# Spike-coded tokens through a top-2 mixture-of-experts feed-forward layer

A Trainium2 kernel in Tile, and a series of changes to it. Each change is traced through the code, then its result is given.

`sparse` treats 2048 tokens as 16 blocks of 128, forms running states with matmuls in the `wide` banks, and picks the few rows that need work in two halves, `chain(0, ...)` and `chain(1, ...)`. Each chain gathers up to two rows of `w1r` per slot into `w1g` by indirect DMA from GpSimd, while hooks passed as `between` issue other work into the chain's gaps. Units in `order` then add the two rows, apply Gelu on ScalarE, transpose on TensorE, multiply by `w2_sb`, and `give` returns the sums to token order through `back`. Eight PSUM tiles of 2 KiB (`wide`, `mid`, `small`) fill the eight banks, with small results cut from the top of a bank by `few`. Dependencies between engines follow the code order of reads and writes to each tile, from which semaphore waits are generated.

## The inputs

The reference program's inputs, by name, type and shape:

~~~text
x: float32 [32, 64, 256]
cond_1024: float32 [32, 256]
L0_ffn_router_w: float32 [8, 256]
L0_ffn_w1: float32 [8, 256, 1024]
L0_ffn_w2: float32 [8, 1024, 256]
~~~

## The kernel

This version passes the check below. Parts that the changes do not touch are left out, as marked.

~~~python
from contextlib import ExitStack
import concourse.bass as bass
import concourse.tile as tile
from concourse import mybir
from concourse._compat import with_exitstack
from concourse.ap import dram_disjoint_views
from concourse.masks import make_identity, make_upper_triangular
F32 = mybir.dt.float32
BF16 = mybir.dt.bfloat16
I32 = mybir.dt.int32
U32 = mybir.dt.uint32
AF = mybir.ActivationFunctionType
ALU = mybir.AluOpType
AX = mybir.AxisListType
PSUM = bass.MemoryType.PSUM
DT = 0.001
INV_DT = 999.99995
TINY = 2.0**-126
CAP_FACTOR = 1.25
def tiles_at_most(N, E, K):
    return (K * N + E * 127) // 128
@with_exitstack
# ... lines 23 to 31 left out
):
    nc = tc.nc
    P = 128
    B, T, H = x.shape
    E, _, FF = w1.shape
    N = B * T
    NB = N // P
    HC = H // P
    FC = FF // P
    WE = HC * FF
    assert WE == FC * H
    of = out.rearrange("b t h -> (b t) h")
    const = ctx.enter_context(tc.tile_pool(name="const", bufs=1))
    wpool = ctx.enter_context(tc.tile_pool(name="weights", bufs=1))
    dram = ctx.enter_context(tc.tile_pool(name="dram", bufs=1, space=bass.MemoryType.DRAM))
    cond_sb = const.tile([B, H], F32, name="cond_sb")
    nc.scalar.dma_start(cond_sb, cond)
    x_sb = const.tile([P, NB, H], F32, name="x_sb")
# ... lines 50 to 52 left out
    rw_sb = const.tile([E, H], F32, name="rw_sb")
    nc.scalar.dma_start(rw_sb, router_w)
    w2_sb = wpool.tile([P, E * WE], F32, name="w2_sb")
# ... lines 56 to 65 left out
    spk_dram = dram.tile([N, H], F32, name="spk_dram")
    y_dram = dram.tile([tiles_at_most(N, E, 2) * P, H], F32, name="y_dram")
    shape = (B, T, H, E, FF)
    bad_i = const.tile([P, 1], I32, name="bad_i")
# ... lines 70 to 78 left out
SB = 32
RE = 32
@with_exitstack
def sparse(ctx, tc, xf, x_sb, cond_sb, rw_sb, w1r, w2_sb, out, bad_i, shape):
    nc = tc.nc
    P = 128
    B, T, H, E, FF = shape
    K = 2
    N = B * T
    NB = N // P
    HC = H // P
    FC = FF // P
    WE = HC * FF
    CAP = max(1, int(CAP_FACTOR * N / E * K))
    JT = NB * SB // P
    BT = NB // JT
    W = 2
    JW = JT // W
    BW = NB // W
    D = P // RE
    Q = E // D
    FAR = 4096.0
    assert E * H <= FAR
    FEW = 2.0**100
    UP = 128.0
    TOP = 512.0
    sc = ctx.enter_context(tc.tile_pool(name="sc", bufs=1))
# ... lines 106 to 110 left out
    warm = sc.tile([P, 4], F32, name="warm")
    nc.vector.memset(warm, 0.0)
    nc.scalar.activation(warm, warm, AF.Sqrt)
    zero = sc.tile([P, 1], F32, name="zero")
    nc.vector.memset(zero, 0.0)
    busy = sc.tile([P, 512], BF16, name="busy")
    nc.vector.memset(busy, 0.0)
    selc = sc.tile([3 * B, B], BF16, name="selc")
    selt = sc.tile([3 * B, B, T], BF16, name="selt")
    nc.gpsimd.memset(selc, 0.0)
    def diagonal(ap, base, value):
        nc.gpsimd.affine_select(
            out=ap,
            in_=ap,
            compare_op=ALU.not_equal,
            fill=value,
            base=base,
            pattern=[[-1, ap.shape[1]]],
            channel_multiplier=1,
        )
    def iota(out, pattern, base=0, channel_multiplier=0):
        nc.gpsimd.iota(
            out,
            pattern=pattern,
            base=base,
            channel_multiplier=channel_multiplier,
            allow_small_or_imprecise_dtypes=True,
        )
    for c in range(3):
        diagonal(selc[c * B : (c + 1) * B, :], 0, 1.0)
    trib = sc.tile([P, P], F32, name="trib")
# ... lines 142 to 147 left out
    hid = sc.tile([P, HC], I32, name="hid")
    nc.gpsimd.iota(hid, pattern=[[P, HC]], base=0, channel_multiplier=1)
    hsq = sc.tile([P, HC], I32, name="hsq")
    hlo = sc.tile([P, HC], I32, name="hlo")
    hhi = sc.tile([P, HC], I32, name="hhi")
    nc.gpsimd.tensor_tensor(hsq, hid, hid, ALU.mult)
    C = E + 2
    rwc = sc.tile([P, HC, 3, C + 2], BF16, name="rwc")
    dm = sc.tile([P, P], BF16, name="dm")
# ... lines 157 to 161 left out
    tri = sc.tile([P, P], BF16, name="tri")
    make_upper_triangular(nc, tri)
    tri_up = sc.tile([P, P], BF16, name="tri_up")
    tri_next = sc.tile([P, P], BF16, name="tri_next")
# ... lines 166 to 173 left out
    iota_s = sc.tile([P, SB, BT], BF16, name="iota_s")
    iota(iota_s, [[1, SB], [0, BT]], base=1 + int(UP))
    ident = sc.tile([P, P], F32, name="ident")
    make_identity(nc, ident)
    turn_r = sc.tile([P, SB, BT], F32, name="turn_r")
    iota(turn_r, [[1, SB], [SB, BT]])
    block_r = sc.tile([1, SB, BT], F32, name="block_r")
    iota(block_r, [[0, SB], [1, BT]])
    one = sc.tile([1, 1], F32, name="one")
# ... lines 183 to 186 left out
    bias = sc.tile([P, C], BF16, name="bias")
    nc.gpsimd.memset(bias, 0.0)
    nc.gpsimd.memset(bias[0:1, E : E + 2], FEW)
    ones = sc.tile([P, P], BF16, name="ones")
    nc.gpsimd.memset(ones, 1.0)
    turn = sc.tile([P, 2], F32, name="turn")
    trs = sc.tile([P, P], BF16, name="trs")
    top = sc.tile([P, P], BF16, name="top")
    nc.gpsimd.memset(top, 0.0)
    diagonal(top, 0, TOP)
    iota_r = sc.tile([P, RE, JW], F32, name="iota_r")
    iota(iota_r, [[1, RE], [0, JW]], base=1 + int(TOP))
    info = sc.tile([P, JT, 4], BF16, name="info")
    nc.gpsimd.memset(info[:, :, 2], 1.0)
    w1_row = sc.tile([P, Q, 2], F32, name="w1_row")
    for d in range(D):
        iota(w1_row[d * RE : (d + 1) * RE], [[D * H, Q], [int(FAR), 2]], base=d * H)
    rwt = sc.tile([P, HC, E], F32, name="rwt")
    rtmp = sc.tile([P, HC, E], F32, name="rtmp")
    def pieces(eng, out3, of, tmp):
        eng.tensor_copy(out3[0], of)
        eng.tensor_tensor(tmp, of, out3[0], ALU.subtract)
        eng.tensor_copy(out3[1], tmp)
        eng.tensor_tensor(tmp, tmp, out3[1], ALU.subtract)
        eng.tensor_copy(out3[2], tmp)
    def bc(ap, n):
        return ap.unsqueeze(2).to_broadcast([P, ap.shape[1], n])
    gp = ctx.enter_context(tc.tile_pool(name="gp", bufs=1))
    w1g = gp.tile([P, W, Q, 2, FF], F32, name="w1g")
    def clear(w, q):
        nc.scalar.copy(w1g[:, w, q, 1, :], zero[:, 0:1].to_broadcast([P, FF]))
    big = ctx.enter_context(tc.tile_pool(name="big", bufs=1))
    work = ctx.enter_context(tc.tile_pool(name="work", bufs=6))
    fw = ctx.enter_context(tc.tile_pool(name="fw", bufs=2))
    psum = ctx.enter_context(tc.tile_pool(name="psum", bufs=1, space=PSUM))
    wide = [psum.tile([P, 512], F32, name=f"wide{i}") for i in range(4)]
    mid = [psum.tile([P, 512], F32, name=f"mid{i}") for i in range(2)]
    small = [psum.tile([P, 512], F32, name=f"small{w}") for w in range(W)]
    used = {}
    def few(bank, cols):
        used[id(bank)] = used.get(id(bank), 0) + cols
        return bank[:, 512 - used[id(bank)] : 512 - used[id(bank)] + cols]
    tell = nc.tensor.matmul
    spun = [0]
    def spin(n, cols=512):
        for _ in range(n):
            spun[0] += 1
            nc.tensor.matmul(wide[spun[0] % 2][:, :cols], busy[:, :P], busy[:, :cols], start=True, stop=True)
    con = big.tile([3 * B, H], BF16, name="con")
    ctmp = big.tile([B, H], F32, name="ctmp")
    ge = big.tile([P, NB, H], BF16, name="ge")
    sums = big.tile([P, NB], BF16, name="sums")
    nb = P // T
    def state(i):
        return wide[i % 4][:, :H]
    rels = [None] * NB
    def steps(i, n=1):
        rel = work.tile([P, n, H], F32, name=f"rel{n}")
        nc.scalar.activation(rel, x_sb[:, i : i + n, :], AF.Relu, scale=DT)
        for r in range(n):
            rels[i + r] = rel[:, r, :]
    def summed_up(i):
        nc.tensor.matmul(state(i), trib, rels[i], start=True, stop=False)
    def begun(i):
        nc.tensor.matmul(
            state(i),
            selt[:, i * nb : (i + 1) * nb, :].rearrange("p b t -> p (b t)"),
            con,
            start=False,
            stop=True,
        )
    def floor(i):
        nc.vector.tensor_scalar(
            ge[:, i, :], state(i), 1.0, None, ALU.is_ge, ALU.add, accum_out=sums[:, i : i + 1]
        )
    sel = big.tile([P, JT, SB, BT], BF16, name="sel")
    nxt = big.tile([P, JT, SB, BT], BF16, name="nxt")
    seld = big.tile([P, JT, SB, BT], BF16, name="seld")
    spt = big.tile([P, JT, HC, P], BF16, name="spt")
    best = big.tile([P, JT, 8], F32, name="best")
    oh = big.tile([P, W, E, JW], BF16, name="oh")
    valid = big.tile([P, JT], BF16, name="valid")
    sq = big.tile([P, JT], F32, name="sq")
    root = big.tile([P, JT], F32, name="root")
    gap = big.tile([P, JT], F32, name="gap")
    rk_w, lg_w, tok_w = [None] * W, [None] * W, [None] * W
    NH = 3
    cum = [None] * NH
    hit = [big.tile([P, Q, D, RE, JW], BF16, name=f"hit{n}") for n in range(NH)]
    more = big.tile([P, E, JW], BF16, name="more")
    most = big.tile([P, JW], F32, name="most")
    over = big.tile([P, JW], BF16, name="over")
    far = big.tile([P, W, Q], F32, name="far")
    idx = [
        [[big.tile([P, 1], U32, name=f"idx{w}{q}{k}") for k in range(2)] for q in range(Q)] for w in range(W)
    ]
    def slots_to_rows(n, q, j):
        return hit[n][:, q, :, :, j].rearrange("p d r -> p (d r)")
    def tiles(n):
        return range(JW) if n < 2 else range(JW, JT)
    members = ((0,), (1, 2))
    def strike(n, q):
        nc.vector.tensor_tensor(
            hit[n][:, q],
            cum[n][:, q * D : (q + 1) * D, :].unsqueeze(2).to_broadcast([P, D, RE, JW]),
            iota_r.unsqueeze(1).to_broadcast([P, D, RE, JW]),
            ALU.is_equal,
        )
    def chain(w, between):
# ... lines 296 to 299 left out
        live = big.tile([P, BW], BF16, name=f"live{w}")
# ... lines 301 to 387 left out
        if w:
            strike(members[w][0], 0)
        nc.vector.tensor_tensor(info[:, js, 1], s1, info[:, js, 0], ALU.subtract)
        ri = few(mid[1], Q * 4).rearrange("p (q c) -> p q c", c=4)
        want = [(n, j) for n in members[w] for j in range(JW)]
        for q in range(Q):
            for s in (slice(0, 1), slice(1, 4)):
                for n, j in want:
                    tell(
                        ri[:, q, s],
                        slots_to_rows(n, q, j),
# ... lines 399 to 412 left out
            for k in range(2):
                nc.gpsimd.indirect_dma_start(
                    out=w1g[:, w, q, k, :],
                    out_offset=None,
                    in_=w1r,
                    in_offset=bass.IndirectOffsetOnAxis(ap=idx[w][q][k], axis=0),
                    bounds_check=E * H - 1,
                    oob_is_err=False,
                )
            between(f"rows{q}")
    place = sc.tile([P, 1], BF16, name="place")
    iota(place, [[1, 1]], channel_multiplier=1)
    blk_j = sc.tile([P, JT], F32, name="blk_j")
    iota(blk_j, [[BT, JT]])
    iota_p = sc.tile([P, P], BF16, name="iota_p")
    iota(iota_p, [[1, P]], base=1)
    iota_o = sc.tile([P, P], F32, name="iota_o")
    iota(iota_o, [[1, P]], base=1)
    own = sc.tile([P, D], F32, name="own")
# ... lines 432 to 434 left out
    what = sc.tile([P, JT, 3], BF16, name="what")
    nc.gpsimd.memset(what[:, :, 2], 1.0)
    xlim = sc.tile([P, 1], F32, name="xlim")
    nc.gpsimd.memset(xlim, -0.9 / (T * DT))
    flag = sc.tile([P, 10], BF16, name="flag")
    nc.gpsimd.memset(flag, 0.0)
    blk = sc.tile([P, JT], F32, name="blk")
    tok1 = sc.tile([P, JT], F32, name="tok1")
    spin(6)
    pieces(nc.vector, [con[c * B : (c + 1) * B, :] for c in range(3)], cond_sb, ctmp)
    for i, n in ((0, 1), (1, 1), (2, 1), (3, 1), (4, 1), (5, 1), (6, 1), (7, 1)):
        steps(i, n)
    for i in range(3):
        summed_up(i)
    for i in range(3):
        begun(i)
        floor(i)
    for i in range(3, BW):
        summed_up(i)
        begun(i)
        floor(i)
# ... lines 456 to 458 left out
        if i == 5:
            nc.vector.tensor_copy(rwc[:, :, 0, C + 1], hhi)
            nc.vector.tensor_copy(rwc[:, :, 1, C + 1], hlo)
    clear(0, 0)
    tp = few(small[1], HC * E).rearrange("p (c e) -> p c e", e=E)
    for c in range(HC):
        nc.tensor.transpose(tp[:, c, :], rw_sb[:, c * P : (c + 1) * P], ident[:E, :E])
    steps(8, 2)
    nc.scalar.activation(rwt, tp, AF.Copy, scale=INV_DT)
    steps(10, 2)
    pieces(nc.gpsimd, [rwc[:, :, c, :E] for c in range(3)], rwt, rtmp)
    def second_states(at):
        if at == "live":
            tb = few(small[1], 2)
            tell(tb[:, 0:1], turn_r[0:1].rearrange("p s q -> p (s q)"), one, start=True, stop=True)
            tell(tb[:, 1:2], block_r.rearrange("p s q -> p (s q)"), one, start=True, stop=True)
            nc.scalar.copy(turn, tb)
            clear(0, 1)
            nc.gpsimd.tensor_scalar(trs, turn_r.rearrange("p s q -> p (s q)"), turn[:, 0:1], None, ALU.is_ge)
            nc.gpsimd.tensor_scalar(blk, blk_j, turn[:, 1:2], None, ALU.add)
            nc.gpsimd.tensor_copy(what[:, :, 1], blk)
            nc.gpsimd.tensor_scalar(tok1, blk, float(P), 1.0, ALU.mult, ALU.add)
            for i in (12, 14):
                steps(i, 2)
            summed_up(8)
        if at == "ranks":
            begun(8)
            summed_up(9)
            begun(9)
        if at == "spikes":
            floor(8)
            summed_up(10)
            begun(10)
        if at == "logits":
            summed_up(11)
            begun(11)
        if at == "places":
            summed_up(12)
            begun(12)
        if at == "rows0":
            floor(9)
        if at == "rows1":
            for i in range(10, NB):
                floor(i)
                if i + 3 < NB:
                    summed_up(i + 3)
                    begun(i + 3)
    def others(at):
        if at == "live":
            nc.vector.tensor_reduce(most, cum[0].rearrange("p e j -> p j e"), AX.X, ALU.max)
            nc.vector.tensor_scalar(over, most, TOP + RE, None, ALU.is_gt)
            nc.vector.tensor_tensor(more, oh[:, 0], over.unsqueeze(1).to_broadcast([P, E, JW]), ALU.mult)
        if at in ("ranks", "spikes", "logits", "places"):
            spin(1, 256)
    chain(0, second_states)
    clear(1, 0)
    clear(1, 1)
    chain(1, others)
    nc.scalar.activation(warm, zero[:, 0:1].to_broadcast([P, 4]), AF.Exp)
    spin(8)
    for w in range(W):
        js = slice(w * JW, (w + 1) * JW)
        nc.vector.tensor_tensor(gap[:, js], best[:, js, 1], best[:, js, 0], ALU.subtract)
        nc.vector.tensor_scalar(valid[:, js], lg_w[w][:, :, E], 0.0, None, ALU.is_lt)
        tok_w[w] = few(small[w], JW)
        for j in range(JW):
            tell(
                tok_w[w][:, j : j + 1],
                sel[:, w * JW + j].rearrange("p s q -> p (s q)"),
                place,
                start=True,
                stop=True,
            )
    g0 = big.tile([P, JT], F32, name="g0")
    g1 = big.tile([P, JT], F32, name="g1")
    nc.scalar.activation(g1, gap, AF.Exp)
    nc.scalar.activation(warm, zero[:, 0:1].to_broadcast([P, 4]), AF.Gelu)
    member = [big.tile([P, JW], BF16, name="member0"), big.tile([P, JT], BF16, name="member1")]
    spot = [big.tile([P, JW], BF16, name="spot0"), big.tile([P, JT], BF16, name="spot1")]
    nc.vector.tensor_tensor(member[0], valid[:, :JW], over, ALU.subtract)
    nc.vector.tensor_copy(member[1][:, :JW], over)
    nc.vector.tensor_copy(member[1][:, JW:], valid[:, JW:])
    at = [None] * W
    for w in range(W):
        n = (w + 1) * JW
        at[w] = few(small[w], n)
        tell(at[w], tri, member[w], start=True, stop=False)
        for j in range(n - 1):
            tell(
                at[w][:, j + 1 :],
                ones,
                member[w][:, j : j + 1].to_broadcast([P, n - 1 - j]),
                start=False,
                stop=j == n - 2,
            )
    ohk = big.tile([P, K, JT, E], BF16, name="ohk")
    for w in range(W):
        js = slice(w * JW, (w + 1) * JW)
        nc.vector.tensor_tensor(ohk[:, 0, js], lg_w[w][:, :, :E], bc(best[:, js, 0], E), ALU.is_equal)
    ohj = [oh[:, w].rearrange("p e j -> p j e") for w in range(W)]
    for w in range(W):
        js = slice(w * JW, (w + 1) * JW)
        nc.vector.tensor_tensor(ohk[:, 0, js], ohk[:, 0, js], ohj[w], ALU.mult)
    for w in range(W):
        js = slice(w * JW, (w + 1) * JW)
        nc.vector.tensor_tensor(ohk[:, 1, js], ohj[w], ohk[:, 0, js], ALU.subtract)
    cc = big.tile([P, K, JT], BF16, name="cc")
    for k in range(K):
        nc.vector.tensor_tensor(cc[:, k, :], ohk[:, k, :, k], valid, ALU.subtract)
    cp = few(small[0], K * JT).rearrange("p (k j) -> p k j", k=K)
    tell(cp.rearrange("p k j -> p (k j)"), trs, cc.rearrange("p k j -> p (k j)"), start=True, stop=False)
    for j in range(JT - 1):
        tell(cp[:, :, j + 1 :], ones, bc(cc[:, :, j], JT - 1 - j), start=False, stop=j == JT - 2)
    for w in range(W):
        nc.vector.tensor_tensor(spot[w], at[w], member[w], ALU.mult)
        js = slice(w * JW, (w + 1) * JW)
        nc.vector.tensor_copy(what[:, js, 0], tok_w[w])
    nc.vector.tensor_scalar(g0, g1, 1.0, None, ALU.add)
    nc.vector.tensor_tensor(tok1, tok1, what[:, :, 0], ALU.add)
    nc.vector.reciprocal(g0, g0)
    pos = big.tile([P, K, JT], F32, name="pos")
    nc.vector.tensor_tensor(pos, cp, tok1.unsqueeze(1).to_broadcast([P, K, JT]), ALU.add)
    nc.vector.tensor_tensor(g1, g1, g0, ALU.mult)
    g = big.tile([P, K, JT, E], F32, name="g")
    gsum = big.tile([P, JT, E], F32, name="gsum")
    gpc = big.tile([P, JT, E, 3], BF16, name="gpc")
    def gated():
        for k, gk in enumerate((g0, g1)):
            nc.vector.tensor_tensor(g[:, k], ohk[:, k], bc(gk, E), ALU.mult)
        for k in range(K):
            nc.vector.scalar_tensor_tensor(
                g[:, k, :, k], pos[:, k, :], float(CAP), g[:, k, :, k], ALU.is_le, ALU.mult
            )
        nc.vector.tensor_tensor(gsum, g[:, 0], g[:, 1], ALU.add)
        pieces(nc.vector, [gpc[:, :, :, c] for c in range(3)], gsum, g[:, 0])
    gate = big.tile([P, W, Q], F32, name="gate")
    back = big.tile([P, W, Q, P], F32, name="back")
    gr_w, ro_w = [None] * W, [None] * W
    def returns(w):
        gr = few(small[w], Q * D * 3).rearrange("p (q d c) -> p q d c", d=D, c=3)
        ro = few(small[w], Q)
        gr_w[w], ro_w[w] = gr, ro
        want = [(n, j) for n in members[w] for j in range(JW)]
        for q in range(Q):
            for n, j in want:
                tell(
                    gr[:, q].rearrange("p d c -> p (d c)"),
                    slots_to_rows(n, q, j),
                    gpc[:, tiles(n)[j], q * D : (q + 1) * D, :].rearrange("p d c -> p (d c)"),
                    start=(n, j) == want[0],
                    stop=(n, j) == want[-1],
                )
            for n, j in want:
                t = tiles(n)[j]
                tell(
                    ro[:, q : q + 1],
                    slots_to_rows(n, q, j),
                    spot[w][:, t : t + 1],
                    start=(n, j) == want[0],
                    stop=(n, j) == want[-1],
                )
    def returned(w):
        gd = big.tile([P, Q, D], F32, name=f"gd{w}")
        nc.vector.tensor_reduce(gd, gr_w[w], AX.X, ALU.add)
        ros = big.tile([P, Q], F32, name=f"ros{w}")
        nc.vector.tensor_copy(ros, ro_w[w])
        nc.vector.tensor_tensor(gd, gd, own.unsqueeze(1).to_broadcast([P, Q, D]), ALU.mult)
        nc.vector.tensor_reduce(gate[:, w, :], gd, AX.X, ALU.add)
        for q in range(Q):
            nc.vector.tensor_scalar(
                back[:, w, q, :], iota_o, ros[:, q : q + 1], gate[:, w, q : q + 1], ALU.is_equal, ALU.mult
            )
    xg = big.tile([P, W, H], F32, name="xg")
    idx_x = [big.tile([P, 1], U32, name=f"idx_x{w}") for w in range(W)]
    idx_s = [big.tile([P, 1], U32, name=f"idx_s{w}") for w in range(W)]
    def tokens(w):
        n = (w + 1) * JW
        onto = big.tile([P, n, P], BF16, name=f"onto{w}")
        nc.vector.tensor_tensor(onto, bc(spot[w], P), iota_p.unsqueeze(1).to_broadcast([P, n, P]), ALU.is_equal)
        to_ps = few(small[w], 3)
        for j in range(n):
            tell(to_ps, onto[:, j, :], what[:, j, :], start=j == 0, stop=j == n - 1)
        return to_ps
    def tokens_x(w, to_ps):
        to = big.tile([P, 3], F32, name=f"to{w}")
        nc.vector.tensor_copy(to, to_ps)
        tk = big.tile([P, 1], F32, name=f"tk{w}")
        nc.vector.scalar_tensor_tensor(tk, to[:, 1:2], float(P), to[:, 0:1], ALU.mult, ALU.add)
        nc.vector.tensor_copy(idx_x[w], tk)
        none = big.tile([P, 1], F32, name=f"none{w}")
        nc.vector.tensor_scalar(none, to[:, 2:3], -2.0 * N, 2.0 * N, ALU.mult, ALU.add)
        nc.vector.tensor_tensor(idx_s[w], tk, none, ALU.add)
        nc.gpsimd.indirect_dma_start(
            out=xg[:, w, :],
            out_offset=None,
            in_=xf,
            in_offset=bass.IndirectOffsetOnAxis(ap=idx_x[w], axis=0),
            bounds_check=N - 1,
            oob_is_err=False,
        )
    worst = big.tile([P, 10], F32, name="worst")
    xhigh = big.tile([P, W * Q], F32, name="xhigh")
    def check(n, op, value, col, parts=P):
        nc.vector.tensor_scalar(
            flag[:parts, n : n + 1], worst[:parts, col : col + 1], value, None, op
        )
    def checks():
        nc.vector.tensor_reduce(worst[:B, 0:1], cond_sb, AX.X, ALU.max)
        nc.vector.tensor_reduce(worst[:B, 1:2], cond_sb, AX.X, ALU.min)
        check(0, ALU.is_ge, 1.0, 0, B)
        check(1, ALU.is_lt, 0.0, 1, B)
        many = big.tile([P, 8], F32, name="many")
        for w in range(W):
            nc.vector.tensor_reduce(many[:, w : w + 1], lg_w[w][:, :, E], AX.X, ALU.min)
            nc.vector.tensor_reduce(many[:, 4 + w : 5 + w], spot[w], AX.X, ALU.max)
            nc.vector.tensor_reduce(many[:, 6 + w : 7 + w], rk_w[w][:, 0], AX.XY, ALU.max)
        for n in (1, 2):
# ... lines 676 to 680 left out
        nc.vector.tensor_reduce(worst[:, 4:5], many[:, 0:2], AX.X, ALU.min)
        check(4, ALU.is_lt, -4.0 * FEW, 4)
        nc.vector.tensor_reduce(worst[:, 5:6], many[:, 2:4], AX.X, ALU.max)
        check(5, ALU.is_gt, TOP + RE, 5)
        red = big.tile([P, W, JW], F32, name="red")
        for w in range(W):
            nc.vector.tensor_reduce(red[:, w], ohj[w], AX.X, ALU.add)
        flat = red.rearrange("p w j -> p (w j)")
        nc.vector.scalar_tensor_tensor(flat, valid, -float(K), flat, ALU.mult, ALU.add)
        nc.vector.tensor_tensor(flat, flat, flat, ALU.mult)
        nc.vector.tensor_reduce(worst[:, 6:7], flat, AX.X, ALU.max)
        check(6, ALU.is_gt, 0.5, 6)
        nc.vector.tensor_reduce(worst[:, 7:8], gap, AX.X, ALU.min)
        check(7, ALU.is_lt, -60.0, 7)
    order = [(w, q) for q in range(Q) for w in range(W)]
    hs, hts, ys = {}, {}, {}
    def add_rows(u, s):
        w, q = order[u]
        g = w1g[:, w, q]
        nc.vector.tensor_tensor(g[:, 0, s], g[:, 0, s], g[:, 1, s], ALU.add)
    def hidden(u, s):
        w, q = order[u]
        if u not in hs:
            hs[u] = fw.tile([P, FF], F32, name="h")
        nc.scalar.activation(hs[u][:, s], w1g[:, w, q, 0, s], AF.Gelu, scale=INV_DT)
    def turn_rows(u, cs):
        if u not in hts:
            hts[u] = fw.tile([P, FC, P], F32, name="ht")
        for c in cs:
            nc.tensor.transpose(
                wide[c // 4][:, c % 4 * P : (c % 4 + 1) * P], hs[u][:, c * P : (c + 1) * P], ident
            )
    def turned(copy, u, cs):
        lo, hi = cs[0], cs[-1] + 1
        copy(
            hts[u][:, lo:hi, :].rearrange("p c s -> p (c s)"),
            wide[lo // 4][:, lo % 4 * P : (lo % 4 + hi - lo) * P],
        )
    def second(u, cs):
        w, q = order[u]
        ys[u] = wide[2 + u % 2][:, :H]
        for c in cs:
            for d in range(D):
                at = (q * D + d) * WE + c * H
                nc.tensor.matmul(
                    ys[u][d * RE : (d + 1) * RE, :],
                    hts[u][:, c, d * RE : (d + 1) * RE],
                    w2_sb[:, at : at + H],
                    start=(c == 0),
                    stop=(c == FC - 1),
                )
    def taken(u):
        y = fw.tile([P, H], F32, name="y")
        nc.vector.tensor_copy(y, ys[u])
        ys[u] = y
    def look(u):
        n = NB // (W * Q)
        junk = fw.tile([P, n * H], BF16, name="junk")
        nc.scalar.activation(
            junk,
            x_sb[:, u * n : (u + 1) * n, :].rearrange("p i h -> p (i h)"),
            AF.Relu,
            bias=xlim,
            accum_out=xhigh[:, u : u + 1],
        )
    views = [v.rearrange("b t h -> (b t) h") for v in dram_disjoint_views(out, W)]
    def give(u):
        w, q = order[u]
        total = mid[w][:, :H]
        nc.tensor.matmul(total, back[:, w, q, :], ys[u], start=(q == 0), stop=(q == Q - 1))
        if q == Q - 1:
            o = fw.tile([P, H], F32, name="o")
            nc.vector.tensor_tensor(o, total, xg[:, w, :], ALU.add)
            nc.gpsimd.indirect_dma_start(
                out=views[w],
                out_offset=bass.IndirectOffsetOnAxis(ap=idx_s[w], axis=0),
                in_=o,
                in_offset=None,
                bounds_check=N - 1,
                oob_is_err=False,
            )
    def quarter(n):
        return slice(n * FF // 4, (n + 1) * FF // 4)
    def half(n):
        return slice(n * FF // 2, (n + 1) * FF // 2)
    for n in range(3):
        add_rows(0, quarter(n))
        hidden(0, quarter(n))
        turn_rows(0, (2 * n, 2 * n + 1))
        if n == 1:
            turned(nc.vector.tensor_copy, 0, (0, 1))
    add_rows(0, quarter(3))
    hidden(0, quarter(3))
    second(0, (0, 1))
    turn_rows(0, (6, 7))
    turned(nc.vector.tensor_copy, 0, (2, 3))
    turned(nc.scalar.copy, 0, (4, 5))
    turned(nc.scalar.copy, 0, (6, 7))
    second(0, (2, 3, 4, 5, 6, 7))
    gated()
# ... lines 781 to 786 left out
    for w in range(W):
        returned(w)
    def turn_all(u):
        turn_rows(u, range(4))
        turn_rows(u, range(4, 8))
        turned(nc.vector.tensor_copy, u, range(4))
        turned(nc.scalar.copy, u, range(4, 8))
    turn_all(1)
    to_ps = [tokens(w) for w in range(W)]
# ... lines 796 to 798 left out
    for u in range(1, last + 1):
        second(u, range(FC // 2))
        give(u - 1)
        look(u - 1)
# ... lines 803 to 812 left out
        if u < last:
            turn_all(u + 1)
        second(u, range(FC // 2, FC))
        if u == last:
            bad_ps = few(small[0], 10)
            tell(bad_ps, ones, flag, start=True, stop=True)
        taken(u)
    give(last)
    nbad = big.tile([P, 1], F32, name="nbad")
# ... lines 822 to 824 left out
def general(ctx, tc, x_sb, cond_sb, rw_sb, w1, w2_sb, out, spk_dram, y_dram, shape):
    nc = tc.nc
    P = 128
    B, T, H, E, FF = shape
    K = 2
    N = B * T
    NB = N // P
    HC = H // P
    FC = FF // P
    WE = HC * FF
    CAP = max(1, int(CAP_FACTOR * N / E * K))
    NT = tiles_at_most(N, E, K)
    MAXT = -(-min(K * CAP, N) // P)
    GB = 4
    NG = NB // GB
    BG = GB * P // T
    of = out.rearrange("b t h -> (b t) h").rearrange("(i p) h -> p i h", p=P)
    gc = ctx.enter_context(tc.tile_pool(name="gc", bufs=1))
    w1_sb = gc.tile([P, E * WE], F32, name="w1_sb")
# ... lines 844 to 848 left out
    ident = gc.tile([P, P], F32, name="ident")
    make_identity(nc, ident)
    tri = gc.tile([P, P], F32, name="tri")
    make_upper_triangular(nc, tri)
    trib = gc.tile([P, P], F32, name="trib")
# ... lines 854 to 856 left out
    ones = gc.tile([P, P], F32, name="ones")
    nc.gpsimd.memset(ones, 1.0)
    def iota_f(name, shape, pattern, base=0, channel_multiplier=0):
        t_i = gc.tile(shape, I32, name=name + "_i")
        nc.gpsimd.iota(t_i, pattern=pattern, base=base, channel_multiplier=channel_multiplier)
        t_f = gc.tile(shape, F32, name=name)
        nc.vector.tensor_copy(t_f, t_i)
        return t_f
    iota_p = iota_f("iota_p", [P, P], [[1, P]])
    iota_t = iota_f("iota_t", [P, NT], [[1, NT]])
# ... lines 867 to 869 left out
    slot_u = gc.tile([P, K, NB], U32, name="slot_u")
    gate = gc.tile([P, K, NB], F32, name="gate")
    idx_u = gc.tile([P, NT], U32, name="idx_u")
    off_i = gc.tile([P, NT], I32, name="off_i")
    with ExitStack() as s1:
        big = s1.enter_context(tc.tile_pool(name="big", bufs=1))
        work = s1.enter_context(tc.tile_pool(name="work", bufs=2))
        ps_c = s1.enter_context(tc.tile_pool(name="ps_c", bufs=2, space=PSUM))
        ps_t = s1.enter_context(tc.tile_pool(name="ps_t", bufs=2, space=PSUM))
        ps_1 = s1.enter_context(tc.tile_pool(name="ps_1", bufs=1, space=PSUM))
        initT = big.tile([P, HC, B], F32, name="initT")
        rwT = big.tile([P, HC, E], F32, name="rwT")
        for c in range(HC):
            tp = ps_t.tile([P, 512], F32, tag="tp", name=f"tpi{c}")
            nc.tensor.transpose(tp[:, :B], cond_sb[:B, c * P : (c + 1) * P], ident[:B, :B])
            nc.vector.tensor_copy(initT[:, c, :], tp[:, :B])
            tp = ps_t.tile([P, 512], F32, tag="tp", name=f"tpr{c}")
            nc.tensor.transpose(tp[:, :E], rw_sb[:, c * P : (c + 1) * P], ident[:E, :E])
            nc.vector.tensor_copy(rwT[:, c, :], tp[:, :E])
        lg_ps = ps_1.tile([P, NB, E], F32, name="lg_ps")
        for g in range(NG):
            rates = work.tile([P, GB, H], F32, name="rates")
# ... lines 892 to 894 left out
            spk = work.tile([P, HC, GB * P], F32, name="spk")
            for c in range(HC):
                cs = ps_c.tile([P, BG, T], F32, name="cs")
# ... lines 898 to 907 left out
                acc = work.tile([P, BG, T + 1], F32, name="acc")
                nc.vector.tensor_copy(acc[:, :, 0:1], ini)
                nc.vector.tensor_tensor(acc[:, :, 1:], cs, ini.to_broadcast([P, BG, T]), ALU.add)
                rnd = work.tile([P, BG, T + 1], I32, name="rnd")
                nc.vector.tensor_copy(rnd, acc)
                above = work.tile([P, BG, T + 1], F32, name="above")
# ... lines 914 to 923 left out
            spt = work.tile([P, GB, H], F32, name="spt")
            for i in range(GB):
# ... lines 926 to 933 left out
                tp = ps_t.tile([P, 512], F32, tag="tp", name=f"tps{g}_{i}")
# ... lines 935 to 941 left out
            )
        def bc(ap, n):
            return ap.unsqueeze(2).to_broadcast([P, ap.shape[1], n])
        pr = big.tile([P, NB, E], F32, name="pr")
        red = big.tile([P, NB], F32, name="red")
# ... lines 947 to 954 left out
        oh = big.tile([P, K, NB, E], F32, name="oh")
        top = big.tile([P, K, NB], F32, name="top")
        tmp = big.tile([P, NB, E], F32, name="tmp")
# ... lines 958 to 971 left out
        cum_ps = ps_1.tile([P, K * NB * E], F32, name="cum_ps")
        nc.tensor.matmul(cum_ps, tri, ohf, start=True, stop=True)
        tot_ps = ps_1.tile([P, K, NB, E], F32, name="tot_ps")
# ... lines 975 to 977 left out
        tot = big.tile([P, K, NB, E], F32, name="tot")
# ... lines 979 to 981 left out
        while d < NB:
            nxt = big.tile([P, K, NB, E], F32, name=f"sums{d}")
# ... lines 984 to 987 left out
        pos = big.tile([P, K, NB, E], F32, name="pos")
# ... lines 989 to 992 left out
        place = big.tile([P, K * NB], F32, name="place")
        nc.vector.tensor_reduce(place, pos.rearrange("p k b e -> p (k b) e"), AX.X, ALU.add)
        keep = big.tile([P, K * NB], F32, name="keep")
# ... lines 996 to 999 left out
        kept = big.tile([P, K, E], F32, name="kept")
        nc.vector.tensor_scalar(kept, sums[:, :, NB - 1, :], float(CAP), None, ALU.min)
        rows = big.tile([P, E], F32, name="rows")
        nc.vector.tensor_tensor(rows, kept[:, 0, :], kept[:, 1, :], ALU.add)
        over = big.tile([P, E, MAXT], F32, name="over")
# ... lines 1005 to 1007 left out
        ntile = big.tile([P, E], F32, name="ntile")
# ... lines 1009 to 1011 left out
        while d < E:
            nxt = big.tile([P, E], F32, name=f"ends{d}")
# ... lines 1014 to 1016 left out
        base = big.tile([P, K, E], F32, name="base")
# ... lines 1018 to 1020 left out
        past = big.tile([P, NT, E], F32, name="past")
# ... lines 1022 to 1024 left out
        texp = big.tile([P, NT], F32, name="texp")
# ... lines 1026 to 1031 left out
        slot = big.tile([P, K * NB], F32, name="slot")
# ... lines 1033 to 1037 left out
        part_i = big.tile([P, K * NB], I32, name="part_i")
        nc.vector.tensor_scalar(part_i, slot_f.bitcast(I32), P - 1, None, ALU.bitwise_and)
        part = big.tile([P, K * NB], F32, name="part")
        nc.vector.tensor_copy(part, part_i)
        tl = big.tile([P, K * NB], F32, name="tl")
# ... lines 1043 to 1046 left out
        hit = big.tile([P, K * NB, NT], F32, name="hit")
# ... lines 1048 to 1050 left out
        idx_ps = ps_1.tile([P, NT], F32, name="idx_ps")
        for j in range(K * NB):
            i = j % NB
            sel = work.tile([P, P], F32, name="sel")
# ... lines 1055 to 1061 left out
    with ExitStack() as s2:
        xp = s2.enter_context(tc.tile_pool(name="xp", bufs=4))
        hp = s2.enter_context(tc.tile_pool(name="hp", bufs=2))
        yp = s2.enter_context(tc.tile_pool(name="yp", bufs=3))
        ps_x = s2.enter_context(tc.tile_pool(name="ps_x", bufs=1, space=PSUM))
        ps_h = s2.enter_context(tc.tile_pool(name="ps_h", bufs=3, space=PSUM))
        ps_ht = s2.enter_context(tc.tile_pool(name="ps_ht", bufs=2, space=PSUM))
        ps_y = s2.enter_context(tc.tile_pool(name="ps_y", bufs=2, space=PSUM))
        def first(t):
            xg = xp.tile([P, H], F32, name="xg")
# ... lines 1072 to 1084 left out
            xt_ps = ps_x.tile([P, HC, P], F32, name="xt_ps")
            for c in range(HC):
                nc.tensor.transpose(xt_ps[:, c, :], xg[:, c * P : (c + 1) * P], ident)
            xt = xp.tile([P, HC, P], F32, name="xt")
            nc.vector.tensor_copy(xt, xt_ps)
            h = hp.tile([P, FF], F32, name="h")
            for f in range(FF // 512):
                h_ps = ps_h.tile([P, 512], F32, name="h_ps")
# ... lines 1093 to 1102 left out
        def second(t, off, h):
            ht = hp.tile([P, FC, P], F32, name="ht")
            for f in range(FF // 512):
                ht_ps = ps_ht.tile([P, 4, P], F32, name="ht_ps")
                for j in range(4):
                    fc = 4 * f + j
                    nc.tensor.transpose(ht_ps[:, j, :], h[:, fc * P : (fc + 1) * P], ident)
                nc.vector.tensor_copy(ht[:, 4 * f : 4 * f + 4, :], ht_ps)
            y_ps = ps_y.tile([P, H], F32, name="y_ps")
            for fc in range(FC):
                nc.tensor.matmul(
                    y_ps,
                    ht[:, fc, :],
                    w2_sb[:, bass.ds(off + fc * H, H)],
                    start=(fc == 0),
                    stop=(fc == FC - 1),
                )
            y = yp.tile([P, H], F32, name="y")
            nc.scalar.copy(y, y_ps)
            nc.sync.dma_start(y_dram[t * P : (t + 1) * P, :], y)
# ... lines 1123 to 1129 left out
    with tc.tile_pool(name="op", bufs=4) as op:
        for i in range(NB):
            acc = x_sb[:, i, :]
            for k in range(K):
                yk = op.tile([P, H], F32, tag=f"yk{k}", name=f"yk{k}_{i}")
# ... lines 1135 to 1140 left out
                res = op.tile([P, H], F32, tag=f"res{k}", name=f"res{k}_{i}")
# ... lines 1142 to 1146 left out
_INS = ["x", "cond_1024", "L0_ffn_router_w", "L0_ffn_w1", "L0_ffn_w2"]
_OUTS = [((32, 64, 256), "float32")]
def kernel(**inputs):
# ... lines 1150 to 1156 left out
    for name in _INS:
        a = _np.ascontiguousarray(inputs[name])
        arrays[f"in_{name}_dram"] = a
        args.append(nc.dram_tensor(f"in_{name}_dram", a.shape, _mybir.dt.from_np(a.dtype), kind="ExternalInput").ap())
    for i, (shape, dtype) in enumerate(_OUTS):
        dt = _mybir.dt.from_np(_np.dtype(dtype))
        args.append(nc.dram_tensor(f"out_{i}_dram", shape, dt, kind="ExternalOutput").ap())
# ... lines 1164 to 1169 left out
~~~

## The check

Each version is built for the chip and then run in the instruction-level simulator with its race detector on. The run must end, and the outputs must be finite and agree with the reference within bounds. A version can fail by a data race (a PSUM bank conflict among them), a semaphore race, a deadlock, NaN or inf, wrong values, a read of memory that it has not written, or a refusal by the build. The simulator fills memory that was never written with NaN and refuses most reads of bytes that still belong to an earlier tile. Tile gives a tile its slot at its first write; tiles of one tag take their slots in the order in which the code first writes them, while other ready work may be reordered; a deadlock over slots is found when the kernel is built.

## Change 1, to the kernel above

~~~diff
--- before.py
+++ after.py
@@ -469,19 +469,18 @@
     pieces(nc.gpsimd, [rwc[:, :, c, :E] for c in range(3)], rwt, rtmp)
     def second_states(at):
         if at == "live":
+            summed_up(8)
+        if at == "ranks":
             tb = few(small[1], 2)
             tell(tb[:, 0:1], turn_r[0:1].rearrange("p s q -> p (s q)"), one, start=True, stop=True)
             tell(tb[:, 1:2], block_r.rearrange("p s q -> p (s q)"), one, start=True, stop=True)
             nc.scalar.copy(turn, tb)
-            clear(0, 1)
             nc.gpsimd.tensor_scalar(trs, turn_r.rearrange("p s q -> p (s q)"), turn[:, 0:1], None, ALU.is_ge)
             nc.gpsimd.tensor_scalar(blk, blk_j, turn[:, 1:2], None, ALU.add)
             nc.gpsimd.tensor_copy(what[:, :, 1], blk)
             nc.gpsimd.tensor_scalar(tok1, blk, float(P), 1.0, ALU.mult, ALU.add)
             for i in (12, 14):
                 steps(i, 2)
-            summed_up(8)
-        if at == "ranks":
             begun(8)
             summed_up(9)
             begun(9)
@@ -493,6 +492,7 @@
             summed_up(11)
             begun(11)
         if at == "places":
+            clear(0, 1)
             summed_up(12)
             begun(12)
         if at == "rows0":
@@ -503,6 +503,17 @@
                 if i + 3 < NB:
                     summed_up(i + 3)
                     begun(i + 3)
+    g0 = big.tile([P, JT], F32, name="g0")
+    g1 = big.tile([P, JT], F32, name="g1")
+    ohk = big.tile([P, K, JT, E], BF16, name="ohk")
+    ohj = [oh[:, w].rearrange("p e j -> p j e") for w in range(W)]
+    def choices(w):
+        js = slice(w * JW, (w + 1) * JW)
+        nc.vector.tensor_tensor(gap[:, js], best[:, js, 1], best[:, js, 0], ALU.subtract)
+        nc.vector.tensor_scalar(valid[:, js], lg_w[w][:, :, E], 0.0, None, ALU.is_lt)
+        nc.vector.tensor_tensor(ohk[:, 0, js], lg_w[w][:, :, :E], bc(best[:, js, 0], E), ALU.is_equal)
+        nc.vector.tensor_tensor(ohk[:, 0, js], ohk[:, 0, js], ohj[w], ALU.mult)
+        nc.vector.tensor_tensor(ohk[:, 1, js], ohj[w], ohk[:, 0, js], ALU.subtract)
     def others(at):
         if at == "live":
             nc.vector.tensor_reduce(most, cum[0].rearrange("p e j -> p j e"), AX.X, ALU.max)
@@ -510,16 +521,15 @@
             nc.vector.tensor_tensor(more, oh[:, 0], over.unsqueeze(1).to_broadcast([P, E, JW]), ALU.mult)
         if at in ("ranks", "spikes", "logits", "places"):
             spin(1, 256)
+        if at == "spikes":
+            choices(0)
     chain(0, second_states)
     clear(1, 0)
     clear(1, 1)
     chain(1, others)
     nc.scalar.activation(warm, zero[:, 0:1].to_broadcast([P, 4]), AF.Exp)
-    spin(8)
+    spin(2)
     for w in range(W):
-        js = slice(w * JW, (w + 1) * JW)
-        nc.vector.tensor_tensor(gap[:, js], best[:, js, 1], best[:, js, 0], ALU.subtract)
-        nc.vector.tensor_scalar(valid[:, js], lg_w[w][:, :, E], 0.0, None, ALU.is_lt)
         tok_w[w] = few(small[w], JW)
         for j in range(JW):
             tell(
@@ -529,15 +539,22 @@
                 start=True,
                 stop=True,
             )
-    g0 = big.tile([P, JT], F32, name="g0")
-    g1 = big.tile([P, JT], F32, name="g1")
+    spin(2)
+    choices(1)
     nc.scalar.activation(g1, gap, AF.Exp)
     nc.scalar.activation(warm, zero[:, 0:1].to_broadcast([P, 4]), AF.Gelu)
+    cc = big.tile([P, K, JT], BF16, name="cc")
+    for k in range(K):
+        nc.vector.tensor_tensor(cc[:, k, :], ohk[:, k, :, k], valid, ALU.subtract)
     member = [big.tile([P, JW], BF16, name="member0"), big.tile([P, JT], BF16, name="member1")]
     spot = [big.tile([P, JW], BF16, name="spot0"), big.tile([P, JT], BF16, name="spot1")]
     nc.vector.tensor_tensor(member[0], valid[:, :JW], over, ALU.subtract)
     nc.vector.tensor_copy(member[1][:, :JW], over)
     nc.vector.tensor_copy(member[1][:, JW:], valid[:, JW:])
+    cp = few(small[0], K * JT).rearrange("p (k j) -> p k j", k=K)
+    tell(cp.rearrange("p k j -> p (k j)"), trs, cc.rearrange("p k j -> p (k j)"), start=True, stop=False)
+    for j in range(JT - 1):
+        tell(cp[:, :, j + 1 :], ones, bc(cc[:, :, j], JT - 1 - j), start=False, stop=j == JT - 2)
     at = [None] * W
     for w in range(W):
         n = (w + 1) * JW
@@ -551,38 +568,22 @@
                 start=False,
                 stop=j == n - 2,
             )
-    ohk = big.tile([P, K, JT, E], BF16, name="ohk")
-    for w in range(W):
-        js = slice(w * JW, (w + 1) * JW)
-        nc.vector.tensor_tensor(ohk[:, 0, js], lg_w[w][:, :, :E], bc(best[:, js, 0], E), ALU.is_equal)
-    ohj = [oh[:, w].rearrange("p e j -> p j e") for w in range(W)]
-    for w in range(W):
-        js = slice(w * JW, (w + 1) * JW)
-        nc.vector.tensor_tensor(ohk[:, 0, js], ohk[:, 0, js], ohj[w], ALU.mult)
-    for w in range(W):
-        js = slice(w * JW, (w + 1) * JW)
-        nc.vector.tensor_tensor(ohk[:, 1, js], ohj[w], ohk[:, 0, js], ALU.subtract)
-    cc = big.tile([P, K, JT], BF16, name="cc")
-    for k in range(K):
-        nc.vector.tensor_tensor(cc[:, k, :], ohk[:, k, :, k], valid, ALU.subtract)
-    cp = few(small[0], K * JT).rearrange("p (k j) -> p k j", k=K)
-    tell(cp.rearrange("p k j -> p (k j)"), trs, cc.rearrange("p k j -> p (k j)"), start=True, stop=False)
-    for j in range(JT - 1):
-        tell(cp[:, :, j + 1 :], ones, bc(cc[:, :, j], JT - 1 - j), start=False, stop=j == JT - 2)
-    for w in range(W):
-        nc.vector.tensor_tensor(spot[w], at[w], member[w], ALU.mult)
-        js = slice(w * JW, (w + 1) * JW)
-        nc.vector.tensor_copy(what[:, js, 0], tok_w[w])
-    nc.vector.tensor_scalar(g0, g1, 1.0, None, ALU.add)
-    nc.vector.tensor_tensor(tok1, tok1, what[:, :, 0], ALU.add)
-    nc.vector.reciprocal(g0, g0)
+    spin(4)
     pos = big.tile([P, K, JT], F32, name="pos")
     nc.vector.tensor_tensor(pos, cp, tok1.unsqueeze(1).to_broadcast([P, K, JT]), ALU.add)
-    nc.vector.tensor_tensor(g1, g1, g0, ALU.mult)
     g = big.tile([P, K, JT, E], F32, name="g")
     gsum = big.tile([P, JT, E], F32, name="gsum")
     gpc = big.tile([P, JT, E, 3], BF16, name="gpc")
     def gated():
+        for w in range(W):
+            nc.vector.tensor_tensor(spot[w], at[w], member[w], ALU.mult)
+            js = slice(w * JW, (w + 1) * JW)
+            nc.vector.tensor_copy(what[:, js, 0], tok_w[w])
+        nc.vector.tensor_scalar(g0, g1, 1.0, None, ALU.add)
+        nc.vector.tensor_tensor(tok1, tok1, what[:, :, 0], ALU.add)
+        nc.vector.reciprocal(g0, g0)
+        nc.vector.tensor_tensor(pos, cp, tok1.unsqueeze(1).to_broadcast([P, K, JT]), ALU.add)
+        nc.vector.tensor_tensor(g1, g1, g0, ALU.mult)
         for k, gk in enumerate((g0, g1)):
             nc.vector.tensor_tensor(g[:, k], ohk[:, k], bc(gk, E), ALU.mult)
         for k in range(K):
~~~

The change moves the `turn` block and `clear(0, 1)` to later hooks of `chain(0, ...)`, groups the choice arithmetic into `choices(w)`, reorders the `cp` matmuls, and moves the `spot`, `what`, `g0`, `g1` and `tok1` updates into `gated`. Two things are to be checked: whether `clear(0, 1)` precedes the gather into `w1g[:, 0, 1, 1, :]`, and whether the `pos` that `gated` compares with `CAP` includes the updated `tok1`.

`clear(0, 1)` is a ScalarE copy of zeros into `w1g[:, 0, 1, 1, :]`. The indirect DMA of the first chain with `q` 1 and `k` 1 writes the same block, and `oob_is_err=False` with `bounds_check=E * H - 1` makes it skip rows with a larger index. These DMA lines close the body of `for q in range(Q):` in `chain`, and only `between(f"rows{q}")` follows them. The `places` hook is therefore traced ahead of this gather, and the write-after-write dependency makes the DMA wait for the zeros. Skipped rows hold zero.

`pos` is written twice. The first write, below `spin(4)`, uses `tok1` while it still holds `blk` times 128 plus 1. `gated` copies both halves of `tok_w` into `what[:, js, 0]`, adds `what[:, :, 0]` to `tok1`, and rewrites all K * JT = 8 columns of `pos` before `scalar_tensor_tensor` compares them with `CAP`. The early value has no reader, and `returns` and `tokens`, which read `spot` and `what`, are called below `gated()`. In the same function `g0` becomes `g1` plus 1, then its reciprocal, and then scales `g1` once.

Verdict: it passes the check.

Result: the version passed the check.

## Change 2, on top of change 1

~~~diff
--- before.py
+++ after.py
@@ -492,7 +492,6 @@
             summed_up(11)
             begun(11)
         if at == "places":
-            clear(0, 1)
             summed_up(12)
             begun(12)
         if at == "rows0":
@@ -571,6 +570,7 @@
     spin(4)
     pos = big.tile([P, K, JT], F32, name="pos")
     nc.vector.tensor_tensor(pos, cp, tok1.unsqueeze(1).to_broadcast([P, K, JT]), ALU.add)
+    nc.vector.tensor_tensor(g1, g1, g0, ALU.mult)
     g = big.tile([P, K, JT, E], F32, name="g")
     gsum = big.tile([P, JT, E], F32, name="gsum")
     gpc = big.tile([P, JT, E, 3], BF16, name="gpc")
@@ -785,14 +785,14 @@
         add_rows(1, half(n))
         hidden(1, half(n))
     taken(0)
-    for w in range(W):
-        returned(w)
+    returned(0)
     def turn_all(u):
         turn_rows(u, range(4))
         turn_rows(u, range(4, 8))
         turned(nc.vector.tensor_copy, u, range(4))
         turned(nc.scalar.copy, u, range(4, 8))
     turn_all(1)
+    returned(1)
     to_ps = [tokens(w) for w in range(W)]
     for w in range(W):
         tokens_x(w, to_ps[w])
~~~

The change removes `clear(0, 1)` from the `places` hook, adds a multiply of `g1` by `g0` ahead of `gated`, and puts `returned(1)` after `turn_all(1)`. Two things are to be checked: whether every row of `w1g[:, 0, 1, 1, :]` is written before `add_rows` reads it, and whether `g0` holds its reciprocal at every multiply into `g1`, with `g1` scaled exactly once.

`order` lists `w` fastest, so its entry 2 is (0, 1), whose `add_rows` adds `g[:, 1, s]`, the block `w1g[:, 0, 1, 1, :]`. With the `places` call gone, the remaining clears are `clear(0, 0)`, `clear(1, 0)` and `clear(1, 1)`. A slot whose second index exceeds `E * H - 1` is skipped by the gather, so its row there is never written. That is a real fault, but it lies behind another one.

`g0` is a tile of `big` with one buffer. Its writers are `nc.vector.tensor_scalar(g0, g1, 1.0, None, ALU.add)` and the reciprocal, both inside `gated`, and `gated()` is called only after the first unit's `second` calls. The new `nc.vector.tensor_tensor(g1, g1, g0, ALU.mult)` stands outside, right after `pos`. It has `g1` from the `Exp` and nothing in `g0`; the write in `gated` must even wait for this read. The multiply stands above every call of `add_rows`, so it is met first: VectorE reads memory that nothing has written. `gated` would also scale `g1` a second time.

Verdict: it reads memory that it has not written, or goes out of bounds.

Result: the version read memory that it had not written, or went out of bounds.

~~~text
RuntimeError: Attempt to read data for sbuf tensor g0_344 (id: 91) accessed memory that's uninitialized
~~~

## Change 3, on top of change 1

~~~diff
--- before.py
+++ after.py
@@ -492,7 +492,6 @@
             summed_up(11)
             begun(11)
         if at == "places":
-            clear(0, 1)
             summed_up(12)
             begun(12)
         if at == "rows0":
@@ -524,6 +523,7 @@
         if at == "spikes":
             choices(0)
     chain(0, second_states)
+    clear(0, 1)
     clear(1, 0)
     clear(1, 1)
     chain(1, others)
@@ -785,14 +785,14 @@
         add_rows(1, half(n))
         hidden(1, half(n))
     taken(0)
-    for w in range(W):
-        returned(w)
+    returned(0)
     def turn_all(u):
         turn_rows(u, range(4))
         turn_rows(u, range(4, 8))
         turned(nc.vector.tensor_copy, u, range(4))
         turned(nc.scalar.copy, u, range(4, 8))
     turn_all(1)
+    returned(1)
     to_ps = [tokens(w) for w in range(W)]
     for w in range(W):
         tokens_x(w, to_ps[w])
~~~

The change moves `clear(0, 1)` from the `places` hook to just after `chain(0, second_states)`, and moves `returned(1)` from before `turn_all(1)` to after it. Two things are to be checked: whether `back[:, 1]` is complete before `give` reads it, and whether `w1g[:, 0, 1, 1, :]` holds the gathered rows, with zeros elsewhere, when `add_rows` reads it.

`returned(1)` writes `back[:, 1, q, :]` for every `q`, from `gr_w[1]` and `ro_w[1]` in `small[1]`. `turn_all(1)` transposes into `wide[0]` and `wide[1]`, which are other banks. The first reader with `w` 1 is `give(1)`, issued by `give(u - 1)` in the loop's pass with `u` 2, after `returned(1)`. That place holds.

`chain(0, second_states)` contains the indirect DMA into `w1g[:, 0, 1, 1, :]`, and the new `clear(0, 1)` stands below that call. The order of events follows from the tracked write-after-write dependency: the gather lands its rows, the ScalarE copy waits for it, and then `zero` is copied over all 128 partitions and FF columns of the block. `clear(1, 0)` and `clear(1, 1)` stand above `chain(1, others)`, ahead of their own gathers.

When `add_rows` handles `order[2]`, which is (0, 1), it adds zero to `g[:, 0, s]`. Every second row fetched for experts 4 to 7 in the first half is lost before the Gelu. The accesses are ordered and the numbers finite, but the output values are wrong.

Verdict: it gives wrong values.

Result: the version gave wrong values.

~~~text
output 0 (32, 64, 256): relative error 6.494e-02 (under 2e-2 is asked for); farthest at (8, 22, 182): 10.336838722229004 for 36.55542755126953
~~~

## Change 4, on top of change 1

~~~diff
--- before.py
+++ after.py
@@ -708,15 +708,14 @@
         if u not in hts:
             hts[u] = fw.tile([P, FC, P], F32, name="ht")
         for c in cs:
-            nc.tensor.transpose(
-                wide[c // 4][:, c % 4 * P : (c % 4 + 1) * P], hs[u][:, c * P : (c + 1) * P], ident
-            )
+            nc.tensor.transpose(turning(u, c, c + 1), hs[u][:, c * P : (c + 1) * P], ident)
+    def turning(u, lo, hi):
+        n = 4 if u else 2
+        bank = (wide[:2] + mid)[lo // n]
+        return bank[:, lo % n * P : (lo % n + hi - lo) * P]
     def turned(copy, u, cs):
         lo, hi = cs[0], cs[-1] + 1
-        copy(
-            hts[u][:, lo:hi, :].rearrange("p c s -> p (c s)"),
-            wide[lo // 4][:, lo % 4 * P : (lo % 4 + hi - lo) * P],
-        )
+        copy(hts[u][:, lo:hi, :].rearrange("p c s -> p (c s)"), turning(u, lo, hi))
     def second(u, cs):
         w, q = order[u]
         ys[u] = wide[2 + u % 2][:, :H]
@@ -785,14 +784,14 @@
         add_rows(1, half(n))
         hidden(1, half(n))
     taken(0)
-    for w in range(W):
-        returned(w)
+    returned(0)
     def turn_all(u):
         turn_rows(u, range(4))
         turn_rows(u, range(4, 8))
         turned(nc.vector.tensor_copy, u, range(4))
         turned(nc.scalar.copy, u, range(4, 8))
     turn_all(1)
+    returned(1)
     to_ps = [tokens(w) for w in range(W)]
     for w in range(W):
         tokens_x(w, to_ps[w])
~~~

The change adds `turning`, which spreads the transposes of `u` equal to 0 over `wide[0]`, `wide[1]`, `mid[0]` and `mid[1]`, two chunks per bank, and puts `returned(1)` after `turn_all(1)`. Two things are to be checked: whether no value still needed in `mid[1]`, `ri` included, is disturbed by those transposes, and whether `turned` empties `mid[0]` before `give(0)` writes `total` there.

For `u` 0, `turning` divides by 2, so chunks 6 and 7 go to bank 3 of `wide[:2] + mid`, which is `mid[1]`, columns 0:256. `few` counts down from column 512. `assert E * H <= FAR` with H = 256 bounds E by 16 and Q by 4, so the two `ri` views need at most 32 columns. The Trainium skill's page "PSUM — Partial Sum Buffer" states that a starting matmul clears status bits of the bank, not data, so the bytes of `ri` outside columns 0:256 stay. Columns 0:256 are the same ones `give` uses as `total`, so the passing kernel keeps no earlier value there past `give(1)`.

Chunks 4 and 5 lie in `mid[0]`, columns 0:256. `turned(nc.scalar.copy, 0, (4, 5))` moves them to `hts[0]`, then `second(0, (2, 3, 4, 5, 6, 7))` reads them, `taken(0)` copies the sum, and `give(0)` needs that copy as `ys[0]`. The write of `total` thus follows the emptying through data. For `u` 1 and above the divisor is 4, so transposes use only `wide[0]` and `wide[1]`, and `total` stays intact between units. `returned(1)` still precedes `give(1)`.

Verdict: it passes the check.

Result: the version passed the check.

## Change 5, on top of change 4

~~~diff
--- before.py
+++ after.py
@@ -766,17 +766,19 @@
     for n in range(3):
         add_rows(0, quarter(n))
         hidden(0, quarter(n))
-        turn_rows(0, (2 * n, 2 * n + 1))
-        if n == 1:
-            turned(nc.vector.tensor_copy, 0, (0, 1))
+        if n < 2:
+            turn_rows(0, (2 * n, 2 * n + 1))
+    turned(nc.vector.tensor_copy, 0, (0, 1))
+    turned(nc.scalar.copy, 0, (2, 3))
     add_rows(0, quarter(3))
     hidden(0, quarter(3))
     second(0, (0, 1))
+    turn_rows(0, (4, 5))
+    turned(nc.vector.tensor_copy, 0, (4, 5))
+    second(0, (2, 3))
     turn_rows(0, (6, 7))
-    turned(nc.vector.tensor_copy, 0, (2, 3))
-    turned(nc.scalar.copy, 0, (4, 5))
     turned(nc.scalar.copy, 0, (6, 7))
-    second(0, (2, 3, 4, 5, 6, 7))
+    second(0, (4, 5, 6, 7))
     gated()
     for w in range(W):
         returns(w)
~~~

The change reorders the first unit so that chunks 4 to 7 are transposed after `second(0, (0, 1))`, and interleaves the `turned` copies with smaller `second` calls. Two things are to be checked: whether each chunk of `hts[0]` is transposed and copied before `second` reads it, and whether the accumulation into `ys[0]` in `wide[2]` survives the transposes issued between its matmuls.

`quarter(n)` covers 256 columns of `hs[0]`, which are chunks 2n and 2n + 1. The loop computes quarters 0 to 2 and transposes chunks 0 to 3; both pairs are copied to `hts[0]` before `second(0, (0, 1))`. Chunks 4 and 5 come from quarter 2, already computed, and are transposed and copied before `second(0, (2, 3))`. Chunks 6 and 7 come from quarter 3, whose `hidden` stands above the first `second`, and are copied before `second(0, (4, 5, 6, 7))`. Each read has its transpose and its copy ahead of it, and the tracked dependencies make TensorE wait for the copies.

`ys[0]` is `wide[2][:, :H]`. The transposes between its matmuls go to `mid[0]` for chunks 4 and 5 and to `mid[1]` for 6 and 7. The Trainium skill's page "PSUM — Partial Sum Buffer" limits the clearing of status bits to the bank that a starting matmul writes. Each `d` writes its own 32 partitions, opens with `c == 0` and closes with `c == FC - 1`, so all eight terms add up in an undisturbed bank.

Verdict: it passes the check.

Result: the version passed the check.

## Change 6, on top of change 4

~~~diff
--- before.py
+++ after.py
@@ -766,17 +766,19 @@
     for n in range(3):
         add_rows(0, quarter(n))
         hidden(0, quarter(n))
-        turn_rows(0, (2 * n, 2 * n + 1))
-        if n == 1:
-            turned(nc.vector.tensor_copy, 0, (0, 1))
+        if n < 2:
+            turn_rows(0, (2 * n, 2 * n + 1))
+    turned(nc.vector.tensor_copy, 0, (0, 1))
+    turned(nc.scalar.copy, 0, (2, 3))
     add_rows(0, quarter(3))
     hidden(0, quarter(3))
     second(0, (0, 1))
+    turn_rows(0, (4, 5))
+    turned(nc.vector.tensor_copy, 0, (4, 5))
+    second(0, (2, 3))
     turn_rows(0, (6, 7))
-    turned(nc.vector.tensor_copy, 0, (2, 3))
-    turned(nc.scalar.copy, 0, (4, 5))
     turned(nc.scalar.copy, 0, (6, 7))
-    second(0, (2, 3, 4, 5, 6, 7))
+    second(0, (4, 5, 6, 7))
     gated()
     for w in range(W):
         returns(w)
@@ -784,14 +786,14 @@
         add_rows(1, half(n))
         hidden(1, half(n))
     taken(0)
-    returned(0)
+    for w in range(W):
+        returned(w)
     def turn_all(u):
         turn_rows(u, range(4))
         turn_rows(u, range(4, 8))
         turned(nc.vector.tensor_copy, u, range(4))
         turned(nc.scalar.copy, u, range(4, 8))
     turn_all(1)
-    returned(1)
     to_ps = [tokens(w) for w in range(W)]
     for w in range(W):
         tokens_x(w, to_ps[w])
~~~

The change interleaves the first unit's `turn_rows`, `turned` and `second` calls in smaller pieces, and issues `returned` for both values of `w` before `turn_all(1)`. Two things are to be checked: whether all eight chunks of `hts[0]` are filled before `second` reads them, and whether `gr_w[1]` and `ro_w[1]` hold their finished sums when `returned(1)` reads them.

`turn_rows(0, ...)` is called for the pairs (0, 1), (2, 3), (4, 5) and (6, 7), and `turned` once for each. The first two pairs are copied before `second(0, (0, 1))`, the third before `second(0, (2, 3))`, and the fourth before `second(0, (4, 5, 6, 7))`. Their sources in `hs[0]` come from quarters 0 to 3, and `hidden(0, quarter(3))` stands above all three `second` calls. The four copies fill the eight chunks, each ahead of its reader.

`returns(1)` runs in the loop below `gated()`, before `taken(0)`. `members[1]` is (1, 2) and JW is 2, so `want` has four entries. For each `q`, the four matmuls into `gr[:, q]` open at `want[0]` and close at `want[-1]` before the four into `ro[:, q]` open. The groups in `small[1]` follow each other, so a later start clears bits but no finished sum. `returned(1)` reads these columns through tracked read-after-write dependencies. `turn_all(1)` and `tokens(1)` come after it, and the `to_ps` of `tokens` is a new set of columns.

Verdict: it passes the check.

Result: the version passed the check.

## Change 7, on top of change 1

~~~diff
--- before.py
+++ after.py
@@ -785,14 +785,14 @@
         add_rows(1, half(n))
         hidden(1, half(n))
     taken(0)
-    for w in range(W):
-        returned(w)
+    returned(0)
     def turn_all(u):
         turn_rows(u, range(4))
         turn_rows(u, range(4, 8))
         turned(nc.vector.tensor_copy, u, range(4))
         turned(nc.scalar.copy, u, range(4, 8))
     turn_all(1)
+    returned(1)
     to_ps = [tokens(w) for w in range(W)]
     for w in range(W):
         tokens_x(w, to_ps[w])
~~~

The change issues `returned(0)` before `turn_all(1)` as before and moves `returned(1)` to after it, ahead of the `tokens` calls. Two things are to be checked: whether `gr_w[1]` and `ro_w[1]` in `small[1]` keep their sums until the later `returned(1)` reads them, and whether `back[:, 1, 0, :]` is written before `give(1)` uses it.

`gr_w[1]` and `ro_w[1]` are views that `few` cuts from `small[1]`, filled by `returns(1)` with each group closed at `want[-1]`. The call now standing between is `turn_all(1)`: `turn_rows` writes chunks 0 to 3 into `wide[0]` and 4 to 7 into `wide[1]`, and the two `turned` copies write `hts[1]` in SBUF. The `psum` pool holds 4 + 2 + 2 tiles of 2 KiB, one per bank, so none of this reaches `small[1]`. `tokens(1)`, which does write there, takes fresh columns and stands after `returned(1)`. The sums are intact when VectorE reads them.

`order[1]` is (1, 0), so `give(1)` multiplies by `back[:, 1, 0, :]`. In the loop `give` is called as `give(u - 1)`: the pass with `u` 1 issues `give(0)`, which reads `back[:, 0, 0, :]` from `returned(0)`, and the pass with `u` 2 issues `give(1)`. `returned(1)` writes every `back[:, 1, q, :]` above the loop, and the tracked dependency makes TensorE wait for that VectorE write.

Verdict: it passes the check.

Result: the version passed the check.

## Change 8, to the kernel above

~~~diff
--- before.py
+++ after.py
@@ -784,14 +784,14 @@
         add_rows(1, half(n))
         hidden(1, half(n))
     taken(0)
-    for w in range(W):
-        returned(w)
+    returned(0)
     def turn_all(u):
         turn_rows(u, range(4))
         turn_rows(u, range(4, 8))
         turned(nc.vector.tensor_copy, u, range(4))
         turned(nc.scalar.copy, u, range(4, 8))
     turn_all(1)
+    returned(1)
     to_ps = [tokens(w) for w in range(W)]
     for w in range(W):
         tokens_x(w, to_ps[w])
~~~

The change splits the loop over `returned`, leaving `returned(0)` before `turn_all(1)` and placing `returned(1)` after it, ahead of the `tokens` calls. Two things are to be checked: whether every reader of `back[:, 1]` and `gate[:, 1]` comes after `returned(1)`, and whether nothing issued by `turn_all(1)` overwrites the columns of `small[1]` that hold `gr_w[1]` and `ro_w[1]`.

`gate[:, w, :]` is written by the second `tensor_reduce` in `returned(w)`, and `gate[:, w, q : q + 1]` is the second scalar of the `tensor_scalar` that forms `back[:, w, q, :]` in the same call. `back` is the stationary operand in `give`, with `w, q = order[u]`. Units 0 to 3 are (0, 0), (1, 0), (0, 1) and (1, 1), so the half with `w` 1 is first read by `give(1)`, issued in the loop's pass with `u` 2. `returned(1)` stands above `tokens` and above the loop, hence ahead of each of these reads; of `back`, `give(0)` takes only `back[:, 0, 0, :]`.

`turn_all(1)` issues eight transposes and two copies. The transposes address `wide[c // 4]`, four chunks of 128 columns each in `wide[0]` and `wide[1]`; the copies fill `hts[1]`, a tile of the `fw` pool in SBUF. `gr_w[1]` and `ro_w[1]` lie in `small[1]`, a separate 2 KiB tile and therefore a separate bank. Neither their data nor their status bits are touched, and `returned(1)` reads the closed sums of `returns(1)`.

Verdict: it passes the check.

Result: the version passed the check.
